# A change to a kernel

A Trainium2 kernel in raw Bass. Each change is traced through the code before it is run; then its result is given, and at the end why.

## The inputs

The reference program's inputs, by name, type and shape:

~~~text
x: float32 [2, 1024, 256]
ctx_768: float32 [2, 64, 192]
L0_xattn_Wq: float32 [256, 256]
L0_xattn_bq: float32 [256]
L0_xattn_Wk: float32 [192, 256]
L0_xattn_bk: float32 [256]
L0_xattn_Wv: float32 [192, 256]
L0_xattn_bv: float32 [256]
L0_xattn_W1: float32 [256, 512]
L0_xattn_b1: float32 [512]
L0_xattn_W2: float32 [512, 256]
L0_xattn_b2: float32 [256]
L0_ffn_wi: float32 [1024, 256]
L0_ffn_bi: float32 [1024]
L0_ffn_wo: float32 [256, 1024]
L0_ffn_bo: float32 [256]
L0_ffn_lora_A: float32 [8, 16, 256]
L0_ffn_lora_B: float32 [8, 1024, 16]
L0_ffn_gate_w: float32 [8, 256]
L0_ffn_gate_b: float32 [8]
L1_xattn_Wq: float32 [256, 256]
L1_xattn_bq: float32 [256]
L1_xattn_Wk: float32 [192, 256]
L1_xattn_bk: float32 [256]
L1_xattn_Wv: float32 [192, 256]
L1_xattn_bv: float32 [256]
L1_ffn_weight: float32 [256, 256]
L1_ffn_disha: float32 [64, 256]
~~~

## The kernel

This version passes the check below. Parts that the changes do not touch are left out, as marked.

~~~python
import numpy as np
import concourse.bass as bass
import concourse.mybir as mybir
F32 = mybir.dt.float32
F32R = mybir.dt.float32r
U32 = mybir.dt.uint32
ALU = mybir.AluOpType
ACT = mybir.ActivationFunctionType
AX = mybir.AxisListType
P = 128
BATCH, SEQ, D = 2, 1024, 256
KEYS, DC = 64, 192
HEADS = 16
HD = D // HEADS
F1 = 512
DFF, EXPERTS, RANK = 1024, 8, 16
T = 256
NT = T // P
NBLK = BATCH * SEQ // T
BPB = SEQ // T
KC = D // P
PAIRS = HEADS // 2
PW = 2 * HD
GPC = P // PW
CK = DC // 2
NF1 = F1 // P
NFF = DFF // P
GA = EXPERTS * RANK + EXPERTS
SROWS = 3 * PW + HEADS
EPS = 1e-5
SCALE = float(HD) ** -0.5
DPAIRS = PAIRS // 2
NDF = NFF // 2
NDH = NF1 // 2
KV_S = PAIRS * P
HPC = HEADS // KC
KV_B = KC * HPC * KEYS
WIDTHS = {"wq": KC * D, "ga": KC * GA, "w1": KC * F1, "w2": NF1 * D, "lb": DFF, "wi": KC * DFF, "wo": NFF * D,
          "wc": KC * D}
CHUNKS = {"wq": KC, "ga": KC, "w1": KC, "w2": NF1, "lb": 1, "wi": KC, "wo": NFF, "wc": KC}
HIGH_ORDER = ["wq", "w1", "w2", "wi", "ga", "lb", "wo", "wc"]
FIRST = [("ident", P), ("cols", 20), ("kmask", 8), ("pmask", 2)]
KEPT = [("ones_pair", PW), ("b2row", D), ("gbrow", EXPERTS), ("eid", P)]
VROWS = [("vmask", D), ("bvrow0", D)]
PASSING = [("bvrow1", D), ("wq1t", KC * D)]
BQ, B1, BI, BK0, BK1, BQ1 = 0, 2, 6, 14, 16, 18
def build(nc, io):
    sb = lambda name, shape, dt=F32: nc.alloc_sbuf_tensor(name, [shape[0], int(np.prod(shape[1:]))], dt)
    sems = {}
    def sem(name):
        if name not in sems:
            sems[name] = nc.alloc_semaphore(name)
        return sems[name]
    def r3(t, a, lo=0, hi=None, rows=P):
        v = t[0:rows, lo:hi] if hi is not None else t[0:rows, lo:]
        return v.rearrange("p (a n) -> p a n", a=a)
    def pair(name, a, width):
        return tuple(r3(sb(f"{name}_{hl}", [P, width], F32R), a) for hl in "hl")
    def here():
        return -(-nc.sbuf_base // 32) * 32
    def over(name, shape, dt, offset):
        return nc.alloc_sbuf_tensor_at(name, [shape[0], int(np.prod(shape[1:]))], dt, offset=offset)
    room = here()
    hid_h = sb("hid_h", [P, NFF * T], F32R)
    hid_l_at = here()
    hid_l = sb("hid_l", [P, NFF * T], F32R)
    r1 = over("r1", [P, NFF * T], F32, hid_l_at)
    HH, HL, R1 = r3(hid_h, NFF), r3(hid_l, NFF), r3(r1, NFF)
    XTC = pair("xtc", KC, KC * T)
    XTD = pair("xtd", KC, KC * T)
    AT = pair("at", 2, 2 * T)
    ET = pair("et", 1, P)
    x2, x3, x4 = (sb(n, [P, NT * D]) for n in ("x2", "x3", "x4"))
    X2, X3, X4 = (r3(t, NT) for t in (x2, x3, x4))
    xn3, xn4 = (sb(n, [P, NT * D]) for n in ("xn3", "xn4"))
    room_end = nc.sbuf_base
    XTF = pair("xtf", KC, KC * T)
    am = sb("am", [P, 3 * T])
    xn2 = sb("xn2", [P, NT * D])
    wh, wl, raw = {}, {}, {}
    for n, width in WIDTHS.items():
        wh[n] = sb(n + "_h", [P, width], F32R)
        at = here()
        wl[n] = sb(n + "_l", [P, width], F32R)
        raw[n] = over("raw_" + n, [P, width], F32, at)
    WH = {n: r3(wh[n], CHUNKS[n]) for n in WIDTHS}
    WL = {n: r3(wl[n], CHUNKS[n]) for n in WIDTHS}
    def views(t, parts):
        out, at = {}, 0
        for n, width in parts:
            out[n] = t[:, at:at + width]
            at += width
        return out
    first = sb("first", [P, sum(n for _, n in FIRST)])
    kept = sb("kept", [P, sum(n for _, n in KEPT)])
    ident, cols, kmask, pmask = (views(first, FIRST)[n] for n, _ in FIRST)
    ones_pair, b2row, gbrow, eid = (views(kept, KEPT)[n] for n, _ in KEPT)
    nbi = sb("nbi", [P, NFF])
    crow = sb("crow", [P, D])
    mhalf = sb("mhalf", [P, NT])
    ks = sb("ks", [SROWS, BATCH * KV_S], F32R)
    KS = r3(ks, BATCH * PAIRS, rows=SROWS)
    kb = sb("kb", [P, BATCH * KV_B], F32R)
    KB = r3(kb, BATCH * KC)
    v0 = sb("v0", [P, BATCH * D])
    g_h, g_l = sb("g_h", [P, KC * P], F32R), sb("g_l", [P, KC * P], F32R)
    G = (r3(g_h, KC), r3(g_l, KC))
    v1_h, v1_l = sb("v1_h", [P, BATCH * D], F32R), sb("v1_l", [P, BATCH * D], F32R)
    V1 = (v1_h, v1_l)
    gb = sb("gb", [P, BATCH * KEYS])
    xin, xr, xmid, xg, xn1 = (sb(n, [P, NT * D]) for n in ("xin", "xr", "xmid", "xg", "xn1"))
    XIN, XMID, XG = r3(xin, NT), r3(xmid, NT), r3(xg, NT)
    XN = {j: r3(t, NT) for j, t in ((1, xn1), (2, xn2), (3, xn3), (4, xn4))}
    XTA = pair("xta", KC, KC * T)
    QU = pair("qu", KC, KC * T)
    OA = pair("oa", KC, KC * T)
    hs_h = sb("hs_h", [P, NF1 * T], F32R)
    hs_at = here()
    hs_l = sb("hs_l", [P, NF1 * T], F32R)
    hs32 = over("hs32", [P, NF1 * T], F32, hs_at)
    HS, HS32 = (r3(hs_h, NF1), r3(hs_l, NF1)), r3(hs32, NF1)
    stack = sb("stack", [SROWS, PAIRS * T], F32R)
    QS = r3(stack, PAIRS, rows=SROWS)
    mx = sb("mx", [P, NT * HEADS])
    MX = r3(mx, NT)
    ex = sb("ex", [P, PAIRS * T])
    EX = r3(ex, PAIRS)
    rec, o32 = sb("rec", [P, KC * T]), sb("o32", [P, KC * T])
    REC, O32 = r3(rec, KC), r3(o32, KC)
    lnst = {j: (sb(f"st{j}", [P, NT * 6]), sb(f"mv{j}", [P, NT * 2]), sb(f"ve{j}", [P, NT]), sb(f"nm{j}", [P, NT]),
                sb(f"rs{j}", [P, NT]), sb(f"nmr{j}", [P, NT])) for j in (1, 2, 3, 4)}
    lg, srt, srtd, srte = (sb(n, [P, NT * EXPERTS]) for n in ("lg", "srt", "srtd", "srte"))
    idx = sb("idx", [P, NT * EXPERTS], U32)
    idxf = sb("idxf", [P, NT * EXPERTS])
    gsum, grec, gnum, gate = (sb(n, [P, NT]) for n in ("gsum", "grec", "gnum", "gate"))
    sc1 = sb("sc1", [P, NT * KEYS])
    SC1 = r3(sc1, NT)
    mx1, sum1, rec1 = (sb(n, [P, NT]) for n in ("mx1", "sum1", "rec1"))
    place = [room]
    def temp(name, shape, dt=F32):
        n = int(np.prod(shape[1:]))
        t = over(name, shape, dt, place[0])
        place[0] += -(-4 * n // 32) * 32
        assert place[0] <= room_end, (name, place[0] - room_end)
        return t
    a1 = temp("a1", [CK, 2 * D + 2 * BATCH * KEYS])
    kv0 = temp("kv0", [CK, 2 * D + 2 * BATCH * 2 * KEYS])
    kv1 = temp("kv1", [CK, 2 * 2 * D])
    vrows = temp("vrows", [P, sum(n for _, n in VROWS)])
    vmask, bvrow0 = (views(vrows, VROWS)[n] for n, _ in VROWS)
    passing = temp("passing", [P, sum(n for _, n in PASSING)])
    bvrow1, wq1t = (views(passing, PASSING)[n] for n, _ in PASSING)
    kt0_h, kt0_l = temp("kt0_h", [P, KC * P], F32R), temp("kt0_l", [P, KC * P], F32R)
    kd_h, kd_l = temp("kd_h", [P, BATCH * KC * P], F32R), temp("kd_l", [P, BATCH * KC * P], F32R)
    kt1 = temp("kt1", [P, KC * P])
    v1 = temp("v1", [P, BATCH * D])
    late = temp("late", [P, 2 * D])
    CTX, CTXD, WK1, WV1 = 2 * D, 2 * D, 0, 2 * D
    dr_kd = [nc.dram_tensor(n, (P, BATCH * KC * P), F32, kind="Internal").ap() for n in ("dr_kdh", "dr_kdl")]
    psT, psI, psS, psP = (nc.alloc_psum_tensor(n, [P, 1024], F32) for n in ("psT", "psI", "psS", "psP"))
    T_, I_, S_, P_ = (lambda k, t=t: t[:, 512 * k:512 * k + 512] for t in (psT, psI, psS, psP))
    as32 = lambda ap: ap.bitcast(F32)
    x_v = io["x"].rearrange("(b p t) d -> b p t d", p=P, t=NT)
    out_v = io["out"].rearrange("(b p t) d -> b p t d", p=P, t=NT)
    S = sem
    block = nc.Block()
    with block:
        @block.sync
        def _(sp):
            def load_x(b):
                if b > 0:
                    sp.wait_ge(S("ln1_xh"), b * NT)
                    sp.wait_ge(S("xres"), b)
                sp.dma_start(XIN, x_v[b]).then_inc(S("x_in"), 16)
            def stack_q(b, r):
                half = (0, 1, 0)[r]
                sp.wait_ge(S("ql" if half else "qh"), (b + 1) * KC)
                for g in range(GPC):
                    dst = stack[PW * r:PW * r + PW, :].rearrange("p (m g n) -> p m g n", m=KC, g=GPC)[:, :, g, :]
                    sp.dma_start(as32(dst), as32(QU[half][PW * g:PW * g + PW, :, :])).then_inc(S(f"qstack{r}"), 16)
            def keys_out(hl):
                sp.wait_ge(S("kd_h" if hl == 0 else "kd_l"), KC)
                sp.dma_start(dr_kd[hl], as32((kd_h, kd_l)[hl][:, :])).then_inc(S(f"kd_out{hl}"), 16)
            def keys_in(hl, r):
                sp.dma_start(as32(ks[PW * r:PW * r + PW, :]).rearrange("p (m g n) -> p m g n", g=GPC, n=P),
                             dr_kd[hl].rearrange("(g p) (m n) -> p m g n", g=GPC, n=P)).then_inc(S("ks"), 16)
            def load(n):
                sp.dma_start(raw[n][:, :], io[n]).then_inc(S("ld_" + n), 16)
            load_x(0)
            sp.dma_start(first[:, :], io["first"]).then_inc(S("ld_first"), 16)
            sp.dma_start(kept[:, :], io["kept"]).then_inc(S("ld_kept"), 16)
            sp.dma_start(kv0[:, :], io["kv0"]).then_inc(S("ld_kv0"), 16)
# ... lines 193 to 220 left out
        def _(pe):
            mm = nc.tensor.matmul
            def three(out, lhs, rhs, chunks, passes=range(3), start=True, stop=True, **kw):
                n = len(chunks)
                for q in passes:
                    a, b = ((0, 0), (1, 0), (0, 1))[q]
                    for k, c in enumerate(chunks):
                        last = mm(out, lhs(a, c), rhs(b, c), start=start and q == 0 and k == 0,
                                  stop=stop and q == 2 and k == n - 1, **kw)
                return last
            def w(name, m, n=P):
                return lambda a, c: (WH, WL)[a][name][:, c, m:m + n]
            def x_of(halves, lo=0, n=T):
                return lambda a, c: halves[a][:, c, lo:lo + n]
            def transposes(j, b, bank):
                for t in range(NT):
                    pe.wait_ge(S(f"ln{j}_xh"), b * NT + t + 1)
                    for c in range(KC):
                        last = nc.tensor.transpose(bank[:, c * T + t * P:c * T + (t + 1) * P],
                                                   XN[j][:, t, c * P:(c + 1) * P], ident)
                last.then_inc(S(f"ln{j}_T"), 1)
            def split_in(j, b):
                pe.wait_ge(S(f"ln{j}_l"), b + 1)
            def a_queries(b):
                if b == 0:
                    pe.wait_ge(S("lo_w"), 1)
                split_in(1, b)
                if b > 0:
                    pe.wait_ge(S("o32"), (b - 1) * KC + 1)
                for m in range(KC):
                    last = three(P_(0)[:, m * T:(m + 1) * T], w("wq", m * P), x_of(XTA), range(KC))
                last.then_inc(S("q_ps"), 1)
            def a_row_scores(b, t, bank=S_):
                if t == 0:
                    pe.wait_ge(S("qh"), (b + 1) * KC)
                    if b % BPB == 0:
                        pe.wait_ge(S(f"kb{b // BPB}"), 1)
                    if b > 0:
                        pe.wait_ge(S("hs"), b * NDH)
                elif b > 0:
                    pe.wait_ge(S("mx"), b * NT + t)
                for m in range(KC):
                    last = mm(bank(m), QU[0][:, m, t * P:(t + 1) * P], KB[:, b // BPB * KC + m, :], start=True, stop=True)
                last.then_inc(S("row_sc"), 1)
            def a_max_transposes(b):
                pe.wait_ge(S("mx"), (b + 1) * NT)
                if b > 0:
                    pe.wait_ge(S("x1"), b)
                for t in range(NT):
                    last = nc.tensor.transpose(P_(1)[0:HEADS, t * P:(t + 1) * P], MX[:, t, :], ident)
                last.then_inc(S("mxT_ps"), 1)
            def a_scores(b, d):
                if d == 0:
                    if b == 0:
                        pe.wait_ge(S("ks"), 16 * 3)
                        pe.wait_ge(S("ks_ind"), 1)
                    for r in range(3):
                        pe.wait_ge(S(f"qstack{r}"), (b + 1) * 16 * GPC)
                    pe.wait_ge(S("mstack"), b + 1)
                if d >= 2:
                    pe.wait_ge(S("ex"), b * DPAIRS + d - 1)
                for k in range(2):
                    last = mm(S_(d % 2)[:, k * T:(k + 1) * T], KS[:, b // BPB * PAIRS + 2 * d + k, :],
                              QS[:, 2 * d + k, :], start=True, stop=True)
                last.then_inc(S("sc"), 1)
            def a_attend(b, m):
                if m == 0 and b % BPB == 0:
                    pe.wait_ge(S("v0_ready"), b // BPB + 1)
                    pe.wait_ge(S("ld_kept"), 16)
                at = b // BPB * D
                for d in (2 * m, 2 * m + 1):
                    pe.wait_ge(S("ex"), b * DPAIRS + d + 1)
                    for c in (2 * d, 2 * d + 1):
                        rows = slice(PW * (c % GPC), PW * (c % GPC) + PW)
                        mm(P_(m)[rows, 0:T], v0[:, at + c * PW:at + (c + 1) * PW], EX[:, c, :], start=True, stop=True)
                        last = mm(P_(m)[rows, T:2 * T], ones_pair, EX[:, c, :], start=True, stop=True)
                last.then_inc(S("pv"), 1)
            def a_hidden(b, u):
                if u == 0:
                    if b == 0:
                        pe.wait_ge(S("lo_w"), 2)
                    pe.wait_ge(S("ol"), (b + 1) * KC)
                for k in range(2):
                    last = three(S_(u)[:, k * T:(k + 1) * T], w("w1", (2 * u + k) * P), x_of(OA), range(KC))
                last.then_inc(S("hs_ps"), 1)
            def a_out(b):
                if b == 0:
                    pe.wait_ge(S("lo_wp"), 1)
                pe.wait_ge(S("hsl"), (b + 1) * NDH)
                for t in range(NT):
                    last = three(P_(1)[:, t * D:(t + 1) * D], x_of(HS, t * P, P), w("w2", 0, D), range(NF1))
                last.then_inc(S("x1_ps"), 1)
            def f_gate(b, h):
                if b == 0:
                    pe.wait_ge(S("lo_w"), 4)
                split_in(2, b)
                if h is not None:
                    pe.wait_ge(S("ql"), (h + 1) * KC)
                for t in range(NT):
                    last = three(P_(0)[:, t * 256:t * 256 + GA], x_of(XTF, t * P, P), w("ga", 0, GA), range(KC))
                last.then_inc(S("ga_ps"), 1)
            def f_lora_transposes(b):
                pe.wait_ge(S("am"), b + 1)
                for k in range(2 * NT):
                    last = nc.tensor.transpose(T_(1)[:, k * P:(k + 1) * P], am[:, k * P:(k + 1) * P], ident)
                last.then_inc(S("amT"), 1)
            def f_base(b, u):
                if u == 0:
                    if b == 0:
                        pe.wait_ge(S("lo_wp"), 2)
                        pe.wait_ge(S("lo_w"), 3)
                    else:
                        pe.wait_ge(S("x2"), b * NT)
                if u >= 2:
                    pe.wait_ge(S("hid"), b * NDF + u - 1)
                for k in range(2):
                    three(I_(u % 2)[:, k * T:(k + 1) * T], w("wi", (2 * u + k) * P), x_of(XTF), range(KC),
                          start=k == 0, stop=False, skip_group_check=True)
            def f_lora(b, u, which, signal):
                for k in range(2):
                    f = 2 * u + k
                    for q, (x, y) in enumerate(((0, 0), (1, 0), (0, 1))):
                        last = mm(I_(u % 2)[:, k * T:(k + 1) * T], (WH, WL)[x]["lb"][:, 0, f * P:(f + 1) * P],
                                  AT[y][:, which, :], start=False, stop=q == 2, skip_group_check=True)
                last.then_inc(S(signal), 1)
            def f_first(b, u):
                if u == 0:
                    if b == 0:
                        pe.wait_ge(S("lo_w"), 5)
                    pe.wait_ge(S("atl"), b + 1)
                f_lora(b, u, 0, "first_ps")
            def f_second(b, u):
                pe.wait_ge(S("r1"), b * NDF + u + 1)
                f_lora(b, u, 1, "second_ps")
            def f_out(b, t, passes=range(3)):
                if t == 0:
                    if b == 0:
                        pe.wait_ge(S("lo_wp"), 4)
                    pe.wait_ge(S("hidl"), (b + 1) * NDF)
                last = three(I_(0)[:, t * D:(t + 1) * D], x_of((HH, HL), t * P, P), w("wo", 0, D), range(NFF), passes)
                if t == NT - 1 and 2 in passes:
                    last.then_inc(S("x2_ps"), 1)
            def c_scores(b):
                split_in(3, b)
                for t in range(NT):
                    last = three(T_(0)[:, t * KEYS:(t + 1) * KEYS], x_of(XTC, t * P, P),
                                 x_of(G, b // BPB * KEYS, KEYS), range(KC))
                last.then_inc(S("sc1_ps"), 1)
            def c_transpose(b):
                pe.wait_ge(S("ex1"), b + 1)
                nc.tensor.transpose(T_(1)[:, 0:P], sc1[:, :], ident).then_inc(S("ex1T"), 1)
            def c_attend(b):
                pe.wait_ge(S("el"), b + 1)
                at = b // BPB * D
                for t in range(NT):
                    rows = slice(t * KEYS, (t + 1) * KEYS)
                    for q, (x, y) in enumerate(((0, 0), (1, 0), (0, 1))):
                        last = mm(T_(t)[:, 0:D], ET[x][rows, 0, :], V1[y][rows, at:at + D], start=q == 0, stop=q == 2)
                last.then_inc(S("p1"), 1)
            def c_linear(b):
                if b == 0:
                    pe.wait_ge(S("lo_w"), 6)
                split_in(4, b)
                for t in range(NT):
                    last = three(T_(0)[:, t * D:(t + 1) * D], x_of(XTD, t * P, P), w("wc", 0, D), range(KC))
                last.then_inc(S("x4_ps"), 1)
            def keys0():
                pe.wait_ge(S("ld_a1"), 16)
                for m in range(KC):
                    for k in range(2):
                        last = mm(I_(0)[:, m * P:(m + 1) * P], a1[:, k * D + m * P:k * D + (m + 1) * P],
                                  a1[:, CTX + k * P:CTX + (k + 1) * P], start=k == 0, stop=k == 1)
                last.then_inc(S("kt0_ps"), 1)
            def values(out, w_at, b):
                for k in range(2):
                    o = CTXD + k * 2 * P + b * P
                    last = mm(out, kv0[:, o:o + P], w_at[:, k * D:(k + 1) * D], start=k == 0, stop=k == 1)
                return last
            def constant_row():
                pe.wait_ge(S("ld_wo"), 16)
                for f in range(NFF):
                    last = mm(T_(0)[:, 0:D], cols[:, BI + f:BI + f + 1].broadcast_to([P, P]),
                              raw["wo"][:, f * D:(f + 1) * D], start=f == 0, stop=f == NFF - 1)
                last.then_inc(S("crow_ps"), 1)
            def keys1():
                pe.wait_ge(S("ld_kv1"), 16)
                for m in range(KC):
                    for k in range(2):
                        last = mm(I_(0)[:, m * P:(m + 1) * P], kv1[:, WK1 + k * D + m * P:WK1 + k * D + (m + 1) * P],
                                  a1[:, CTX + k * P:CTX + (k + 1) * P], start=k == 0, stop=k == 1)
                last.then_inc(S("kt1_ps"), 1)
            def values1():
                for b in range(BATCH):
                    last = values(I_(1)[:, b * D:(b + 1) * D], kv1[:, WV1:WV1 + 2 * D], b)
                last.then_inc(S("v1_ps"), 1)
# ... lines 416 to 428 left out
            def body(a, f, c, h):
                A_, F_, C_, H_ = (v is not None for v in (a, f, c, h))
# ... lines 431 to 527 left out
        def _(act):
            A = nc.scalar.activation
            def normalise(j, b, src):
                act.wait_ge(S(f"ln{j}_nmr"), b + 1)
                for t in range(NT):
                    A(XN[j][:, t, :], src[:, t, :], ACT.Identity, scale=lnst[j][4][:, t:t + 1],
                      bias=lnst[j][5][:, t:t + 1]).then_inc(S(f"ln{j}_xh"), 1)
            def high(j, b, dst, bank):
                act.wait_ge(S(f"ln{j}_T"), b + 1)
                A(dst[0], bank.rearrange("p (c n) -> p c n", c=KC), ACT.Identity).then_inc(S(f"ln{j}_h"), 1)
            def queries(b):
                act.wait_ge(S("q_ps"), b + 1)
                for m in range(KC):
                    A(QU[0][:, m, :], P_(0)[:, m * T:(m + 1) * T], ACT.Identity,
                      bias=cols[:, BQ + m:BQ + m + 1]).then_inc(S("qh"), 1)
            def maxima(b):
                act.wait_ge(S("mxT_ps"), b + 1)
                A(QS[3 * PW:SROWS, :, :], P_(1)[0:HEADS, 0:T].unsqueeze(1).broadcast_to([HEADS, PAIRS, T]),
                  ACT.Identity).then_inc(S("mstack"), 1)
            def exps(b, d):
                act.wait_ge(S("sc"), b * DPAIRS + d + 1)
                A(EX[:, 2 * d:2 * d + 2, :], S_(d % 2).rearrange("p (k n) -> p k n", k=2), ACT.Exp,
                  scale=SCALE).then_inc(S("ex"), 1)
            def attended(b, m):
                act.wait_ge(S("o32"), b * KC + m + 1)
                A(OA[0][:, m, :], O32[:, m, :], ACT.Identity).then_inc(S("oh"), 1)
            def hidden(b, u):
                act.wait_ge(S("hs_ps"), b * NDH + u + 1)
                for k in range(2):
                    c = 2 * u + k
                    last = A(HS32[:, c, :], S_(u)[:, k * T:(k + 1) * T], ACT.Relu, bias=cols[:, B1 + c:B1 + c + 1])
                last.then_inc(S("hs"), 1)
            def hidden_high(b, u):
                act.wait_ge(S("hs"), b * NDH + u + 1)
                A(HS[0][:, 2 * u:2 * u + 2, :], HS32[:, 2 * u:2 * u + 2, :], ACT.Identity).then_inc(S("hsh"), 1)
            def sorted_exps(b):
                act.wait_ge(S("srtd"), b + 1)
                A(srte[:, :], srtd[:, :], ACT.Exp).then_inc(S("srte"), 1)
            def lora_high(b):
                act.wait_ge(S("amT"), b + 1)
                A(AT[0], T_(1).rearrange("p (c n) -> p c n", c=2), ACT.Identity).then_inc(S("ath"), 1)
            def first_relu(b, u):
                act.wait_ge(S("first_ps"), b * NDF + u + 1)
                for k in range(2):
                    f = 2 * u + k
                    last = A(R1[:, f, :], I_(u % 2)[:, k * T:(k + 1) * T], ACT.Relu, bias=cols[:, BI + f:BI + f + 1])
                last.then_inc(S("r1"), 1)
            def sum_high(b, u):
                act.wait_ge(S("hid"), b * NDF + u + 1)
                A(HH[:, 2 * u:2 * u + 2, :], R1[:, 2 * u:2 * u + 2, :], ACT.Identity).then_inc(S("hidh"), 1)
            def weights_exp(b):
                act.wait_ge(S("sc1"), b + 1)
                A(sc1[:, :], sc1[:, :], ACT.Exp).then_inc(S("ex1"), 1)
            def weights_high(b):
                act.wait_ge(S("ex1T"), b + 1)
                A(ET[0][:, 0, :], T_(1)[:, 0:P], ACT.Identity).then_inc(S("eh"), 1)
            def store(b):
                act.wait_ge(S("x4"), b + 1)
                act.dma_start(out_v[b], X4).then_inc(S("stored"), 16)
            def load(n):
                act.dma_start(raw[n][:, :], io[n]).then_inc(S("ld_" + n), 16)
            def high_weights(n):
                act.wait_ge(S("wc_sum" if n == "wc" else "ld_" + n), 1 if n == "wc" else 16)
                A(wh[n][:, :], raw[n][:, :], ACT.Identity).then_inc(S("hi_w"), 1)
            def body(a, f, c, h):
                A_, F_, C_, H_ = (v is not None for v in (a, f, c, h))
# ... lines 594 to 673 left out
            for m in range(KC):
                A(kt0_h[:, m * P:(m + 1) * P], I_(0)[:, m * P:(m + 1) * P], ACT.Identity,
                  bias=cols[:, BK0 + m:BK0 + m + 1]).then_inc(S("kt0_h"), 1)
            normalise(1, 0, XIN)
            high(1, 0, XTA, T_(1))
            queries(0)
            act.wait_ge(S("qh"), KC)
            for g in range(GPC):
                dst = stack[2 * PW:3 * PW, :].rearrange("p (m g n) -> p m g n", m=KC, g=GPC)[:, :, g, :]
                act.dma_start(as32(dst), as32(QU[0][PW * g:PW * g + PW, :, :])).then_inc(S("qstack2"), 16)
            high_weights("w1")
            maxima(0)
# ... lines 686 to 689 left out
        def _(dve):
            V = nc.vector
            SUB, ADD, MULT, MAX = ALU.subtract, ALU.add, ALU.mult, ALU.max
            def norm_stats(j, b, src):
                st, mv, ve, nm = lnst[j][:4]
                for t in range(NT):
                    V.bn_stats(r3(st, NT)[:, t, :], src[:, t, :]).then_inc(S(f"ln{j}_st"), 1)
                mean_var = r3(mv, NT)
                dve.wait_ge(S(f"ln{j}_st"), (b + 1) * NT)
                for t in range(NT):
                    V.bn_aggr(mean_var[:, t, :], r3(st, NT)[:, t, :]).then_inc(S(f"ln{j}_mv"), 1)
                dve.wait_ge(S(f"ln{j}_mv"), (b + 1) * NT)
                V.tensor_scalar(nm[:, :], mean_var[:, :, 0], -1.0, None, MULT).then_inc(S(f"ln{j}_ve"), 1)
                V.tensor_scalar(ve[:, :], mean_var[:, :, 1], EPS, None, ADD).then_inc(S(f"ln{j}_ve"), 1)
            def low(j, b, dst, bank):
                dve.wait_ge(S(f"ln{j}_h"), b + 1)
                V.tensor_tensor(dst[1], bank.rearrange("p (c n) -> p c n", c=KC), as32(dst[0]), SUB).then_inc(
                    S(f"ln{j}_l"), 1)
            def queries_low(b):
                dve.wait_ge(S("qh"), (b + 1) * KC)
                for m in range(KC):
                    V.scalar_tensor_tensor(out=QU[1][:, m, :], in0=P_(0)[:, m * T:(m + 1) * T],
                                           scalar=cols[:, BQ + m:BQ + m + 1], in1=as32(QU[0][:, m, :]),
                                           op0=ADD, op1=SUB).then_inc(S("ql"), 1)
            def row_max(b, t, ps=psS):
                dve.wait_ge(S("row_sc"), b * NT + t + 1)
                V.reduce_max(MX[:, t, :], ps[:, :].rearrange("p (h k) -> p h k", h=HEADS), AX.X).then_inc(S("mx"), 1)
            def attended(b, m):
                dve.wait_ge(S("pv"), b * KC + m + 1)
                V.reciprocal(REC[:, m, :], P_(m)[:, T:2 * T]).then_inc(S("rec"), 1)
                dve.wait_ge(S("rec"), b * KC + m + 1)
                V.tensor_tensor(O32[:, m, :], P_(m)[:, 0:T], REC[:, m, :], MULT).then_inc(S("o32"), 1)
            def first_residual(b):
                dve.wait_ge(S("x1_ps"), b + 1)
                dve.wait_ge(S("xres"), b + 1)
                if b > 0:
                    dve.wait_ge(S("xg"), b)
                V.tensor_tensor(xmid[:, :], P_(1), xr[:, :], ADD).then_inc(S("x1"), 1)
            def experts(b):
# ... lines 729 to 737 left out
                dve.wait_ge(S("srt"), (b + 1) * NT)
                V.tensor_tensor(r3(srtd, NT), srt3, srt3[:, :, 0:1].broadcast_to([P, NT, EXPERTS]), SUB).then_inc(
                    S("srtd"), 1)
                for t in range(NT):
# ... lines 742 to 745 left out
                for q, at in ((0, 0), (1, 2 * T)):
                    for t in range(NT):
                        V.scalar_tensor_tensor(out=am[:, at + t * P:at + (t + 1) * P], in0=eid,
                                               scalar=idxf3[:, t, q:q + 1], in1=ga3[:, t, 0:P],
                                               op0=ALU.is_equal, op1=MULT).then_inc(S("masked"), 1)
                dve.wait_ge(S("masked"), (b + 1) * 2 * NT)
                V.tensor_tensor(am[:, T:2 * T], am[:, 2 * T:3 * T], am[:, 0:T], SUB).then_inc(S("am"), 1)
            def gates(b):
                dve.wait_ge(S("srte"), b + 1)
                e3 = r3(srte, NT)
                V.reduce_sum(gsum[:, :], e3, AX.X).then_inc(S("gsum"), 1)
                V.tensor_tensor(gnum[:, :], e3[:, :, 0], e3[:, :, 1], ADD).then_inc(S("gsum"), 1)
                dve.wait_ge(S("gsum"), (b + 1) * 2)
                V.reciprocal(grec[:, :], gsum[:, :]).then_inc(S("grec"), 1)
                dve.wait_ge(S("grec"), b + 1)
                V.tensor_tensor(gate[:, :], gnum[:, :], grec[:, :], MULT).then_inc(S("gate"), 1)
            def lora_low(b):
                dve.wait_ge(S("ath"), b + 1)
                V.tensor_tensor(AT[1], T_(1).rearrange("p (c n) -> p c n", c=2), as32(AT[0]), SUB).then_inc(S("atl"), 1)
            def hidden_sum(b, u):
                dve.wait_ge(S("second_ps"), b * NDF + u + 1)
                for k in range(2):
                    f = 2 * u + k
                    last = V.scalar_tensor_tensor(out=R1[:, f, :], in0=I_(u % 2)[:, k * T:(k + 1) * T],
                                                  scalar=nbi[:, f:f + 1], in1=R1[:, f, :], op0=MAX, op1=ADD)
                last.then_inc(S("hid"), 1)
            def second_residual(b):
                dve.wait_ge(S("x2_ps"), b + 1)
                dve.wait_ge(S("xg"), b + 1)
                for t in range(NT):
                    V.scalar_tensor_tensor(out=X2[:, t, :], in0=I_(0)[:, t * D:(t + 1) * D], scalar=gate[:, t:t + 1],
                                           in1=XG[:, t, :], op0=MULT, op1=ADD).then_inc(S("x2"), 1)
            def weights_shift(b):
                dve.wait_ge(S("sc1_ps"), b + 1)
                V.tensor_tensor(SC1, T_(0)[:, 0:NT * KEYS].rearrange("p (t k) -> p t k", t=NT),
                                gb[:, b // BPB * KEYS:(b // BPB + 1) * KEYS].unsqueeze(1).broadcast_to([P, NT, KEYS]), ADD).then_inc(S("sc1b"), 1)
                dve.wait_ge(S("sc1b"), b + 1)
                V.reduce_max(mx1[:, :], SC1, AX.X).then_inc(S("mx1"), 1)
                dve.wait_ge(S("mx1"), b + 1)
                V.tensor_tensor(SC1, SC1, mx1[:, :].unsqueeze(2).broadcast_to([P, NT, KEYS]), SUB).then_inc(
                    S("sc1"), 1)
            def weights_sums(b):
                dve.wait_ge(S("ex1"), b + 1)
                V.reduce_sum(sum1[:, :], SC1, AX.X).then_inc(S("sum1"), 1)
                dve.wait_ge(S("sum1"), b + 1)
                V.reciprocal(rec1[:, :], sum1[:, :]).then_inc(S("rec1"), 1)
            def weights_low(b):
                dve.wait_ge(S("eh"), b + 1)
                V.tensor_tensor(ET[1][:, 0, :], T_(1)[:, 0:P], as32(ET[0][:, 0, :]), SUB).then_inc(S("el"), 1)
            def third_residual(b):
                dve.wait_ge(S("p1"), b + 1)
                dve.wait_ge(S("rec1"), b + 1)
                for t in range(NT):
                    V.scalar_tensor_tensor(out=X3[:, t, :], in0=T_(t)[:, 0:D], scalar=rec1[:, t:t + 1],
                                           in1=X2[:, t, :], op0=MULT, op1=ADD).then_inc(S("x3"), 1)
            def fourth_residual(b):
                dve.wait_ge(S("x4_ps"), b + 1)
                if b > 0:
                    dve.wait_ge(S("stored"), b * 16)
                V.tensor_tensor(x4[:, :], T_(0), x3[:, :], ADD).then_inc(S("x4"), 1)
            def body(a, f, c, h):
                A_, F_, C_, H_ = (v is not None for v in (a, f, c, h))
# ... lines 808 to 869 left out
            def low_weights(n, k=0, parts=1):
                dve.wait_ge(S("hi_w"), HIGH_ORDER.index(n) + 1)
                at = slice(k * WIDTHS[n] // parts, (k + 1) * WIDTHS[n] // parts)
                V.tensor_tensor(wl[n][:, at], raw[n][:, at], as32(wh[n][:, at]), SUB).then_inc(S("lo_w"), 1)
            def diagonal(kd, kt, signal):
                for m in range(KC):
                    V.tensor_tensor(
                        kd[:, :].rearrange("p (b m h k) -> p b m h k", b=BATCH, m=KC, h=2)[:, :, m],
                        as32(kt[:, m * P:(m + 1) * P]).rearrange("p (b k) -> p b k", b=BATCH).unsqueeze(2).broadcast_to(
                            [P, BATCH, 2, KEYS]),
                        pmask.unsqueeze(1).unsqueeze(3).broadcast_to([P, BATCH, 2, KEYS]), MULT).then_inc(S(signal), 1)
            def first_values(b, bank):
                dve.wait_ge(S("v0_ps"), BATCH)
                at = slice(b * D, (b + 1) * D)
                V.tensor_tensor(v0[:, at], bank[:, 0:D], bvrow0, ADD).then_inc(S("v0"), 1)
                dve.wait_ge(S("v0"), b + 1)
                V.tensor_tensor(v0[:, at], v0[:, at], vmask, MULT).then_inc(S("v0_ready"), 1)
            def constant():
                dve.wait_ge(S("crow_ps"), 1)
                dve.wait_ge(S("ld_late"), 16)
                V.scalar_tensor_tensor(out=crow[:, :], in0=late[:, 0:D], scalar=2.0, in1=T_(0)[:, 0:D],
                                       op0=MULT, op1=ADD).then_inc(S("crow"), 1)
                dve.wait_ge(S("kt1_ps"), 1)
                V.tensor_tensor(r3(kt1, KC), I_(0)[:, 0:KC * P].rearrange("p (m n) -> p m n", m=KC),
                                cols[:, BK1:BK1 + KC].unsqueeze(2).broadcast_to([P, KC, P]), ADD).then_inc(S("kt1"), 1)
                dve.wait_ge(S("ld_passing"), 16)
                dve.wait_ge(S("v1_ps"), 1)
                V.tensor_tensor(r3(v1, BATCH), I_(1).rearrange("p (b n) -> p b n", b=BATCH),
                                bvrow1.unsqueeze(1).broadcast_to([P, BATCH, D]), ADD).then_inc(S("v1"), 1)
            def folded():
                dve.wait_ge(S("g_h"), 1)
                V.tensor_tensor(g_l[:, :], T_(0)[:, 0:KC * P], as32(g_h[:, :]), SUB).then_inc(S("g_l"), 1)
                dve.wait_ge(S("v1_h"), 1)
                V.tensor_tensor(v1_l[:, :], v1[:, :], as32(v1_h[:, :]), SUB).then_inc(S("v1_l"), 1)
                dve.wait_ge(S("ld_wc"), 16)
                V.tensor_tensor(r3(raw["wc"], KC), r3(raw["wc"], KC),
                                late[:, D:2 * D].unsqueeze(1).broadcast_to([P, KC, D]), ADD).then_inc(S("wc_sum"), 1)
                low_weights("wc")
            V.memset(mhalf[:, :], -0.5).then_inc(S("mhalf"), 1)
            dve.wait_ge(S("x_in"), 16)
            norm_stats(1, 0, XIN)
            low_weights("wq")
            dve.wait_ge(S("kt0_h"), KC)
            for m in range(KC):
                V.scalar_tensor_tensor(out=kt0_l[:, m * P:(m + 1) * P], in0=I_(0)[:, m * P:(m + 1) * P],
                                       scalar=cols[:, BK0 + m:BK0 + m + 1], in1=as32(kt0_h[:, m * P:(m + 1) * P]),
                                       op0=ADD, op1=SUB).then_inc(S("kt0_l"), 1)
            diagonal(kd_h, kt0_h, "kd_h")
            low(1, 0, XTA, T_(1))
            V.tensor_tensor(r3(kb, BATCH * KC)[:, 0:KC, :].rearrange("p m (h k) -> p m h k", h=8),
                            as32(kt0_h[:, :]).rearrange("p (m b k) -> p m b k", m=KC, b=BATCH)[:, :, 0].unsqueeze(
                                2).broadcast_to([P, KC, 8, KEYS]),
                            kmask.unsqueeze(1).unsqueeze(3).broadcast_to([P, KC, 8, KEYS]), MULT).then_inc(S("kb0"), 1)
            dve.wait_ge(S("kt0_l"), KC)
            diagonal(kd_l, kt0_l, "kd_l")
            V.tensor_scalar(nbi[:, :], cols[:, BI:BI + NFF], -1.0, None, MULT).then_inc(S("nbi"), 1)
            queries_low(0)
            row_max(0, 0)
            row_max(0, 1, psI)
            dve.wait_ge(S("ld_vrows"), 16)
            first_values(0, T_(0)[:, 0:D])
            low_weights("w1")
            first_values(1, T_(0)[:, D:2 * D])
            dve.wait_ge(S("nbi"), 1)
            for i in range(NBLK + 2):
                body(i if i < NBLK else None, i - 1 if 1 <= i <= NBLK else None, i - 2 if i >= 2 else None,
                     i + 1 if i + 1 < NBLK else None)
        @block.gpsimd
        def _(pool):
            G_ = nc.gpsimd
            def scale(j, b):
                _, _, ve, nm, rs, nmr = lnst[j]
                pool.wait_ge(S(f"ln{j}_ve"), (b + 1) * 2)
                G_.tensor_tensor(rs[:, :], ve[:, :], mhalf[:, :], ALU.pow).then_inc(S(f"ln{j}_rs"), 1)
                pool.wait_ge(S(f"ln{j}_rs"), b + 1)
                G_.tensor_tensor(nmr[:, :], nm[:, :], rs[:, :], ALU.mult).then_inc(S(f"ln{j}_nmr"), 1)
            def attended_low(b, m):
                pool.wait_ge(S("oh"), b * KC + m + 1)
                G_.tensor_tensor(OA[1][:, m, :], O32[:, m, :], as32(OA[0][:, m, :]), ALU.subtract).then_inc(S("ol"), 1)
            def hidden_low(b, u):
                pool.wait_ge(S("hsh"), b * NDH + u + 1)
                two = slice(2 * u, 2 * u + 2)
                G_.tensor_tensor(HS[1][:, two, :], HS32[:, two, :], as32(HS[0][:, two, :]), ALU.subtract).then_inc(
                    S("hsl"), 1)
            def sum_low(b, u):
                pool.wait_ge(S("hidh"), b * NDF + u + 1)
                two = slice(2 * u, 2 * u + 2)
                G_.tensor_tensor(HL[:, two, :], R1[:, two, :], as32(HH[:, two, :]), ALU.subtract).then_inc(
                    S("hidl"), 1)
            def gated(b):
                pool.wait_ge(S("gate"), b + 1)
                G_.tensor_tensor(XG, crow[:, :].unsqueeze(1).broadcast_to([P, NT, D]),
                                 gate[:, :].unsqueeze(2).broadcast_to([P, NT, D]), ALU.mult).then_inc(S("gc"), 1)
                pool.wait_ge(S("x1"), b + 1)
                pool.wait_ge(S("gc"), b + 1)
                G_.tensor_tensor(xg[:, :], xg[:, :], xmid[:, :], ALU.add).then_inc(S("xg"), 1)
            def residual(b):
                if b > 0:
                    pool.wait_ge(S("x1"), b)
                pool.wait_ge(S("x_in"), (b + 1) * 16)
                G_.tensor_tensor(r3(xr, NT), XIN, b2row.unsqueeze(1).broadcast_to([P, NT, D]), ALU.add).then_inc(
                    S("xres"), 1)
            def body(a, f, c, h):
                A_, F_, C_, H_ = (v is not None for v in (a, f, c, h))
                if H_:
                    scale(1, h)
                if F_:
                    if f == 0:
                        pool.wait_ge(S("crow"), 1)
                    gated(f)
                    sum_low(f, 0)
                    sum_low(f, 1)
                if a == 0:
                    low_weights("w2", 0, 1)
                if A_:
                    attended_low(a, 0)
                    attended_low(a, 1)
                if A_:
                    hidden_low(a, 0)
                    hidden_low(a, 1)
                if a == 0:
                    low_weights("wi", 0, 2)
                if C_:
                    scale(4, c)
                if F_:
                    sum_low(f, 2)
                    sum_low(f, 3)
                if A_:
                    scale(2, a)
                if H_:
                    residual(h)
                if a == 0:
                    pool.wait_ge(S("crow_ps"), 1)
                    low_weights("wo", 0, 2)
                    low_weights("wo", 1, 2)
                if F_:
                    scale(3, f)
            def low_weights(n, k, parts):
                pool.wait_ge(S("hi_w"), HIGH_ORDER.index(n) + 1)
                at = slice(k * WIDTHS[n] // parts, (k + 1) * WIDTHS[n] // parts)
                G_.tensor_tensor(wl[n][:, at], raw[n][:, at], as32(wh[n][:, at]), ALU.subtract).then_inc(S("lo_wp"), 1)
            pool.wait_ge(S("mhalf"), 1)
            scale(1, 0)
            pool.wait_ge(S("ld_kept"), 16)
            residual(0)
            pool.wait_ge(S("ld_first"), 16)
            pool.wait_ge(S("xres"), 1)
            G_.tensor_scalar(ks[3 * PW:SROWS, :].rearrange("p (b h k) -> p b h k", b=BATCH, h=HEADS),
                             ident[0:HEADS, 0:HEADS].unsqueeze(1).unsqueeze(3).broadcast_to(
                                 [HEADS, BATCH, HEADS, KEYS]), -1.0, None, ALU.mult).then_inc(S("ks_ind"), 1)
            pool.wait_ge(S("ks_ind"), 1)
            pool.wait_ge(S("kt0_h"), KC)
            for m in range(KC):
                last = G_.tensor_tensor(
                    KB[:, KC + m, :].rearrange("p (h k) -> p h k", h=8),
                    as32(kt0_h[:, m * P + KEYS:(m + 1) * P]).unsqueeze(1).broadcast_to([P, 8, KEYS]),
                    kmask.unsqueeze(2).broadcast_to([P, 8, KEYS]), ALU.mult)
            last.then_inc(S("kb1"), 1)
            for i in range(NBLK + 2):
                body(i if i < NBLK else None, i - 1 if 1 <= i <= NBLK else None, i - 2 if i >= 2 else None,
                     i + 1 if i + 1 < NBLK else None)
IN = ["x", "a1", "first", "kept", "wq", "kv0", "vrows", "kv1", "passing", "w1", "w2", "ga", "lb", "late", "wi", "wo",
      "wc"]
def kernel(x, ctx_768, **w):
    import concourse.bacc as bacc
    from concourse.bass_utils import run_bass_kernel_spmd
    def rows(a):
        a = np.asarray(a)
        return a.reshape(-1, P, a.shape[1]).transpose(1, 0, 2).reshape(P, -1)
    def crows(a):
        a = np.asarray(a)
        return a.reshape(2, CK, a.shape[1]).transpose(1, 0, 2).reshape(CK, -1)
    def col(v):
        return np.asarray(v).reshape(-1, P).T
    def every(v):
        return np.broadcast_to(np.asarray(v)[None, :], (P, v.shape[0]))
    p, c = np.arange(P), np.arange(D)
    small = {
        "kmask": (p[:, None] // HD == np.arange(8)[None, :]).astype(np.float32),
        "pmask": (p[:, None] // HD % 2 == np.arange(2)[None, :]).astype(np.float32),
        "ident": np.eye(P, dtype=np.float32),
        "vmask": (p[:, None] // KEYS == (c[None, :] // HD) % 2).astype(np.float32),
        "ones_pair": (p[:, None] // KEYS == np.arange(PW)[None, :] // HD).astype(np.float32),
        "eid": np.broadcast_to((p // RANK).astype(np.float32)[None, :], (P, P)),
        "cols": np.concatenate([col(w[n]) for n in ("L0_xattn_bq", "L0_xattn_b1", "L0_ffn_bi", "L0_xattn_bk",
                                                    "L1_xattn_bk", "L1_xattn_bq")], axis=1),
        "b2row": every(w["L0_xattn_b2"]), "gbrow": every(w["L0_ffn_gate_b"]),
        "bvrow0": every(w["L0_xattn_bv"]), "bvrow1": every(w["L1_xattn_bv"]),
        "wq1t": rows(np.asarray(w["L1_xattn_Wq"]).T),
    }
    side = lambda parts: np.concatenate(parts, axis=1)
    ct = np.asarray(ctx_768).reshape(BATCH * KEYS, DC).T.reshape(2, CK, BATCH, KEYS).transpose(1, 0, 2, 3)
    arrays = {
        "x": np.asarray(x).reshape(BATCH * SEQ, D),
        "a1": side([crows(w["L0_xattn_Wk"]), ct.reshape(CK, -1)]),
        "kv0": side([crows(w["L0_xattn_Wv"]), np.concatenate([ct, ct], axis=3).reshape(CK, -1)]),
        "kv1": side([crows(w["L1_xattn_Wk"]), crows(w["L1_xattn_Wv"])]),
        "vrows": side([small[n] for n, _ in VROWS]),
        "first": side([small[n] for n, _ in FIRST]),
        "kept": side([small[n] for n, _ in KEPT]),
        "passing": side([small[n] for n, _ in PASSING]),
        "late": side([every(w["L0_ffn_bo"]), np.concatenate([np.asarray(w["L1_ffn_disha"])] * 2, axis=0)]),
        "wq": rows(w["L0_xattn_Wq"]), "w1": rows(w["L0_xattn_W1"]), "w2": rows(w["L0_xattn_W2"]),
        "ga": rows(np.concatenate([np.asarray(w["L0_ffn_lora_A"]).reshape(EXPERTS * RANK, D),
                                   np.asarray(w["L0_ffn_gate_w"])], axis=0).T),
        "lb": np.asarray(w["L0_ffn_lora_B"]).transpose(0, 2, 1).reshape(EXPERTS * RANK, DFF),
        "wi": rows(np.asarray(w["L0_ffn_wi"]).T), "wo": rows(np.asarray(w["L0_ffn_wo"]).T),
        "wc": rows(np.asarray(w["L1_ffn_weight"]).T),
    }
    nc = bacc.Bacc("TRN2", target_bir_lowering=False, num_devices=1)
    io, feeds = {}, {}
    for n in IN:
        feeds[f"in_{n}"] = np.ascontiguousarray(arrays[n])
        io[n] = nc.dram_tensor(f"in_{n}", feeds[f"in_{n}"].shape, F32, kind="ExternalInput").ap()
    io["out"] = nc.dram_tensor("out", (BATCH * SEQ, D), F32, kind="ExternalOutput").ap()
# ... lines 1085 to 1088 left out
~~~

## The check

Each version is built for the chip and then run in the instruction-level simulator with its race detector on. The run must end, and the outputs must be finite and agree with the reference within bounds. A version can fail by a data race, a semaphore race, a deadlock, NaN or inf, wrong values, a read of memory that it has not written, or a refusal by the build. The simulator fills memory that was never written with NaN and refuses most reads of bytes that still belong to an earlier tile.

## Change 1, to the kernel above

~~~diff
--- before.py
+++ after.py
@@ -33,13 +33,11 @@
 NDF = NFF // 2
 NDH = NF1 // 2
 KV_S = PAIRS * P
-HPC = HEADS // KC
-KV_B = KC * HPC * KEYS
 WIDTHS = {"wq": KC * D, "ga": KC * GA, "w1": KC * F1, "w2": NF1 * D, "lb": DFF, "wi": KC * DFF, "wo": NFF * D,
           "wc": KC * D}
 CHUNKS = {"wq": KC, "ga": KC, "w1": KC, "w2": NF1, "lb": 1, "wi": KC, "wo": NFF, "wc": KC}
 HIGH_ORDER = ["wq", "w1", "w2", "wi", "ga", "lb", "wo", "wc"]
-FIRST = [("ident", P), ("cols", 20), ("kmask", 8), ("pmask", 2)]
+FIRST = [("ident", P), ("cols", 20), ("pmask", 2)]
 KEPT = [("ones_pair", PW), ("b2row", D), ("gbrow", EXPERTS), ("eid", P)]
 VROWS = [("vmask", D), ("bvrow0", D)]
 PASSING = [("bvrow1", D), ("wq1t", KC * D)]
@@ -93,15 +91,15 @@
         return out
     first = sb("first", [P, sum(n for _, n in FIRST)])
     kept = sb("kept", [P, sum(n for _, n in KEPT)])
-    ident, cols, kmask, pmask = (views(first, FIRST)[n] for n, _ in FIRST)
+    ident, cols, pmask = (views(first, FIRST)[n] for n, _ in FIRST)
     ones_pair, b2row, gbrow, eid = (views(kept, KEPT)[n] for n, _ in KEPT)
     nbi = sb("nbi", [P, NFF])
     crow = sb("crow", [P, D])
     mhalf = sb("mhalf", [P, NT])
     ks = sb("ks", [SROWS, BATCH * KV_S], F32R)
     KS = r3(ks, BATCH * PAIRS, rows=SROWS)
-    kb = sb("kb", [P, BATCH * KV_B], F32R)
-    KB = r3(kb, BATCH * KC)
+    kd_h = sb("kd_h", [P, BATCH * KC * P], F32R)
+    KD = r3(kd_h, BATCH * KC)
     v0 = sb("v0", [P, BATCH * D])
     g_h, g_l = sb("g_h", [P, KC * P], F32R), sb("g_l", [P, KC * P], F32R)
     G = (r3(g_h, KC), r3(g_l, KC))
@@ -151,7 +149,7 @@
     passing = temp("passing", [P, sum(n for _, n in PASSING)])
     bvrow1, wq1t = (views(passing, PASSING)[n] for n, _ in PASSING)
     kt0_h, kt0_l = temp("kt0_h", [P, KC * P], F32R), temp("kt0_l", [P, KC * P], F32R)
-    kd_h, kd_l = temp("kd_h", [P, BATCH * KC * P], F32R), temp("kd_l", [P, BATCH * KC * P], F32R)
+    kd_l = temp("kd_l", [P, BATCH * KC * P], F32R)
     kt1 = temp("kt1", [P, KC * P])
     v1 = temp("v1", [P, BATCH * D])
     late = temp("late", [P, 2 * D])
@@ -253,14 +251,17 @@
             def a_row_scores(b, t, bank=S_):
                 if t == 0:
                     pe.wait_ge(S("qh"), (b + 1) * KC)
-                    if b % BPB == 0:
-                        pe.wait_ge(S(f"kb{b // BPB}"), 1)
+                    if b == 0:
+                        pe.wait_ge(S("kd_h"), KC)
                     if b > 0:
                         pe.wait_ge(S("hs"), b * NDH)
                 elif b > 0:
                     pe.wait_ge(S("mx"), b * NT + t)
                 for m in range(KC):
-                    last = mm(bank(m), QU[0][:, m, t * P:(t + 1) * P], KB[:, b // BPB * KC + m, :], start=True, stop=True)
+                    for g in range(GPC):
+                        rows = slice(PW * g, PW * (g + 1))
+                        last = mm(bank(m)[:, g * P:(g + 1) * P], QU[0][rows, m, t * P:(t + 1) * P],
+                                  KD[rows, b // BPB * KC + m, :], start=True, stop=True)
                 last.then_inc(S("row_sc"), 1)
             def a_max_transposes(b):
                 pe.wait_ge(S("mx"), (b + 1) * NT)
@@ -916,10 +917,6 @@
                                        op0=ADD, op1=SUB).then_inc(S("kt0_l"), 1)
             diagonal(kd_h, kt0_h, "kd_h")
             low(1, 0, XTA, T_(1))
-            V.tensor_tensor(r3(kb, BATCH * KC)[:, 0:KC, :].rearrange("p m (h k) -> p m h k", h=8),
-                            as32(kt0_h[:, :]).rearrange("p (m b k) -> p m b k", m=KC, b=BATCH)[:, :, 0].unsqueeze(
-                                2).broadcast_to([P, KC, 8, KEYS]),
-                            kmask.unsqueeze(1).unsqueeze(3).broadcast_to([P, KC, 8, KEYS]), MULT).then_inc(S("kb0"), 1)
             dve.wait_ge(S("kt0_l"), KC)
             diagonal(kd_l, kt0_l, "kd_l")
             V.tensor_scalar(nbi[:, :], cols[:, BI:BI + NFF], -1.0, None, MULT).then_inc(S("nbi"), 1)
@@ -1018,13 +1015,6 @@
                              ident[0:HEADS, 0:HEADS].unsqueeze(1).unsqueeze(3).broadcast_to(
                                  [HEADS, BATCH, HEADS, KEYS]), -1.0, None, ALU.mult).then_inc(S("ks_ind"), 1)
             pool.wait_ge(S("ks_ind"), 1)
-            pool.wait_ge(S("kt0_h"), KC)
-            for m in range(KC):
-                last = G_.tensor_tensor(
-                    KB[:, KC + m, :].rearrange("p (h k) -> p h k", h=8),
-                    as32(kt0_h[:, m * P + KEYS:(m + 1) * P]).unsqueeze(1).broadcast_to([P, 8, KEYS]),
-                    kmask.unsqueeze(2).broadcast_to([P, 8, KEYS]), ALU.mult)
-            last.then_inc(S("kb1"), 1)
             for i in range(NBLK + 2):
                 body(i if i < NBLK else None, i - 1 if 1 <= i <= NBLK else None, i - 2 if i >= 2 else None,
                      i + 1 if i + 1 < NBLK else None)
@@ -1045,7 +1035,6 @@
         return np.broadcast_to(np.asarray(v)[None, :], (P, v.shape[0]))
     p, c = np.arange(P), np.arange(D)
     small = {
-        "kmask": (p[:, None] // HD == np.arange(8)[None, :]).astype(np.float32),
         "pmask": (p[:, None] // HD % 2 == np.arange(2)[None, :]).astype(np.float32),
         "ident": np.eye(P, dtype=np.float32),
         "vmask": (p[:, None] // KEYS == (c[None, :] // HD) % 2).astype(np.float32),
~~~

### Trace

1. The diff, hunk by hunk.
 - Constants: `HPC` and `KV_B` go, and `FIRST` loses `kmask` (158 columns become 150).
 - Buffers: the unpacking loses `kmask`. `kb`/`KB` (2048 columns, 8192 bytes) become a permanent `kd_h` (512 columns, 2048 bytes) with view `KD`.
 - Temps: `kd_h` leaves the overlaid region, so `kd_l`, `kt1`, `v1` and `late` move down 2048 bytes.
 - PE: `a_row_scores` waits on `kd_h` at b=0 instead of `kb0`/`kb1`. Each K=128, N=512 matmul becomes four with K=32, N=128 in `bank(m)`.
 - DVE: the `kb0` product goes.
 - Pool: the `kt0_h` wait and the two `kb1` products go.
 - Host: the `kmask` array goes.

2. Does any printed line still need a removed name? The `kmask` readers were the DVE `kb0` product and the Pool `kb1` product, both removed. `first`, its views and its host array all follow `FIRST`, so `cols` stays at 128:148 and `pmask` lands at 148:150 on both sides. `keys_out` still finds `kd_h` by closure. The printed lines are consistent.

3. Are the bytes of `KD` right? `diagonal(kd_h, kt0_h, "kd_h")` writes column (b, m, h, k) as `kt[p, m*128 + b*64 + k] * pmask[p, h]`, where `pmask` is 1 when `p // 16 % 2 == h`. Row group g holds local heads 2g and 2g+1. The new output column g*128 + h*64 + k is therefore local head 2g+h, key k. `row_max` reads 16 heads of 64 over two banks, and local head 7 (g=3, h=1) lands at 448:512. Block 0 uses index m, and block 4 uses 2+m. The masked rows contribute zero, so the sums equal the old ones. The values are right if the writes land undisturbed.

4. Does PE read `kd_h` before it is written? At b=0, t=0 it waits `kd_h` >= 2. `diagonal` increments once per m, and each increment covers both batches. Later blocks follow on the same PE queue, and nothing rewrites the tensor. This closes on `pe.wait_ge(S("kd_h"), KC)`.

5. Did the old `kb0` wait also guard a PSUM bank? `row_max(0, 1, psI)` shows that the second score tile uses psI, whose bank 0 held the key product. ACT reads it for `kt0_h`, and DVE reads it in the two `kt0_l` operations. DVE issues those operations before `diagonal(kd_h, ...)`, and its queue is strict FIFO. The Trainium skill's VectorE page says a next op does not start until the pipe empties, except for ops that are not held, and it warns that drain is not a visibility fence for a read after write. Here the hazard is an old PSUM read against a later PE write, and the pipe must have consumed that read before the following products finish. ACT's reads are covered by DVE's `kt0_h` wait. The `low(1, 0, XTA, T_(1))` read no longer precedes the signal, but T_(1) is not the score bank, and `a_queries` waits `ln1_l`. No fault follows here.

6. Does the shorter temp list put a live tensor under a new writer? Room offsets: hid_h 0, hid_l 8192, XTC 16384, XTD 20480, AT 24576, ET 28672, end 39936. The temps reach `kt0_l`'s end at 18432. The moved ones are:
 - `kd_l` 18432:20480, in XTC low;
 - `kt1` 20480:21504 and `v1` 21504:23552, in XTD;
 - `late` 23552:25600, in XTD low and AT high.
 The end is 25600, formerly 27648, so space is ample.

7. Is `late` at risk from AT high, which ACT writes in `lora_high(0)`? The half `late[:, D:2*D]` is 24576:25600, exactly the bytes where the second half of old `v1` lay. `folded()` reads `v1` for `v1_l`, then reads this half of `late` for `wc_sum`, both on DVE. AT high is written only after `am`, through `amT`, and `am` comes from DVE `experts`. The placement of `folded` is in `body`, which is left out. The old overlap already needed `v1_l` before that write, and `wc_sum` is two DVE operations later in the same function, so no printed line shows a break. `kd_l` now meets XTC, which is filled only after `x2`; its DMA out must finish before the `ks` data that block 0 needs. That dependence runs through scores, residuals and `x2`.

8. Are the new operands legal? Both operands start at partition 0, 32, 64 or 96 with 32 rows, both are F32R, and the output is 128 partitions by 128 fp32 columns inside one bank. The output starts are 0, 512, 1024 and 1536 bytes. Each matmul has `start=True` and `stop=True`, so clearing the bank's bits harms no open sum. The instructions are legal taken one at a time.

9. Taken together, may the four run at once? For m=0, t=0, b=0 the queue holds g=0 on rows 0:32 to S_(0) columns 0:128, g=1 on rows 32:64 to 128:256, g=2 on rows 64:96 to 256:384, and g=3 on rows 96:128 to 384:512. No wait stands between them, and only the last one increments `row_sc`. These are four row tiles. The skill's TensorE page states that matmuls in distinct row groups run concurrently, starting about 4 ns apart, while N=128 streams for tens of ns, so their output streams overlap. Completing in program order does not keep those streams apart.

10. Where do they write? All four write S_(0) across all 128 partitions, so they share a bank and every quadrant. The skill's PSUM page says that different row tiles cannot access the same PSUM bank at the same time, that software must synchronise them, and that such writes from one tiling mode raised `PSUM_COLLISION` at 4 or more fp32 columns. Disjoint columns do not help, because the clash is by bank and quadrant.

11. Do other row or column tiles here share a bank? `a_attend` uses K=128 and varies the output partitions, which are column tiles, and those may share a bank on disjoint partitions. `c_attend` uses row tiles 0:64 and 64:128 but sends them to `T_(t)`, two banks. Neither has the new pattern. The new code repeats it for m=1, for t=1 in psI, and in the middle block b=4 and the last block b=7.

12. Weighing: names, values, space, key readiness and the moved temps hold on the printed lines. The unordered row-tile writes into one bank occur at the first row-score group on every schedule, before any output. The forecast is a PSUM bank conflict among the four K=32 matmuls. The remaining doubt is whether the detector models two TensorE row tiles as able to overlap.

Verdict before the run: it fails with a data race (chance of passing: 23 in 100).

### Result

The version failed with a data race.

~~~text
PsumBankConflict: PSUM bank conflict (core 0): PE WRITE(psS) and the earlier PE WRITE(psS) both use PSUM bank 4, partitions 0-31, and nothing orders them: the earlier instruction is PE instruction #21 and engine PE is only synchronized with PE instructions through #20. PSUM collision: two Tensor Engine matmuls from different row tiles (stationary operands at SBUF partitions 0 and 32, tiling mode 32x128) write the same PSUM bank quadrant (partitions 0-127 and 0-127) without ordering. The PE array runs different row tiles of one tiling mode concurrently; on trn2 this is NRT error 1004 (PSUM_COLLISION) at 4 or more fp32 columns per matmul and silently wrong sums at 1-2 columns.
Prior Instruction I-263 :  PE Matmult wait:S[kd_h]>=2 out=[dt.float32@psS_set:[[1024, 128], [1, 128]]] in=[dt.float32r@kd_h_set:[[512, 32], [1, 128]], dt.float32r@qu_h_set:[[512, 32], [1, 128]]] start_tensor_calc=True stop_tensor_calc=True tile_size=(32, 128) tile_position=(0, 0) 
Current Instruction I-264 :  PE Matmult out=[dt.float32@psS_set+128:[[1024, 128], [1, 128]]] in=[dt.float32r@kd_h_set+16384:[[512, 32], [1, 128]], dt.float32r@qu_h_set+16384:[[512, 32], [1, 128]]] start_tensor_calc=True stop_tensor_calc=True tile_size=(32, 128) tile_position=(32, 0) 
~~~

## Trying a fix

Steps 9 and 10 found this fault: I-263 (rows 0:32, position (0, 0)) and I-264 (rows 32:64, position (32, 0)) both write bank 4 of `psS`. A repair must make each row tile wait for the completion of the preceding one; `row_max` needs both tiles in its two banks.

~~~diff
--- before.py
+++ after.py
@@ -258,9 +258,13 @@
                 elif b > 0:
                     pe.wait_ge(S("mx"), b * NT + t)
-                for m in range(KC):
-                    for g in range(GPC):
-                        rows = slice(PW * g, PW * (g + 1))
+                for g in range(GPC):
+                    rows = slice(PW * g, PW * (g + 1))
+                    if g > 0:
+                        pe.wait_ge(S("row_tile"), (b * NT + t) * (GPC - 1) + g)
+                    for m in range(KC):
                         last = mm(bank(m)[:, g * P:(g + 1) * P], QU[0][rows, m, t * P:(t + 1) * P],
                                   KD[rows, b // BPB * KC + m, :], start=True, stop=True)
+                    if g < GPC - 1:
+                        last.then_inc(S("row_tile"), 1)
                 last.then_inc(S("row_sc"), 1)
             def a_max_transposes(b):
~~~

Each row group now writes one block in each bank and signals on its last matmul; the next group waits for it, so no two row tiles meet in a bank. Three increments per score tile match (b * NT + t) * (GPC - 1) + g, if the left-out body calls the tiles once and in order. `kb0` and `kb1` freed two semaphores and one is added. The remaining risk is a fault hidden behind the first, chiefly the moved `late` under AT; it appears smaller than the gain. Chance of passing: 87 in 100.

The patched version passed the check.

The run confirms that the ordered row tiles pass with `kd_h` permanent and the temps moved; the patched version was not run on a chip. The patch cures the fault. It gives up the overlap between row tiles. "Bank 4 of `psS`" means PSUM bank 4, the first of the two in `psS`. "must make each row tile wait" is too strong, since separate banks also serve. "`row_max` needs both tiles in its two banks" is wrong too: each `row_max` reads one score tile, whose 16 heads span the two banks of one PSUM tensor. The count assumed the call order in the left-out `body`.

## Why change 1 failed

The deciding rule stands in the message and in the Trainium skill's PSUM page: writes from different row tiles of one tiling mode into one bank and quadrant need ordering, which neither disjoint columns nor PE program order supplies. The passing kernel used all 128 rows, a single row tile, so its two products never formed such a pair. A chip would be harmed too: the page measured error 1004 at 4 or more fp32 columns, and each of these writes has 128. This kernel was not run on a chip.

The trace in hindsight. Two details are wrong, and neither bears on the verdict. Step 7 puts `wc_sum` two DVE operations after `v1_l`, but it is the very next one in `folded()`. Step 9 lists only the four m=0 matmuls and says that the last increments `row_sc`, but in the failing version the increment is on the last of all eight (m=1, g=3). Steps 9 and 10 decided it. The doubt in step 12, whether the detector models overlapping row tiles, is settled by the message. Step 7 rested partly on the left-out `body` for the place of `folded`. The failing run stopped too early to test it; the patched version keeps the moved temps and passed. Step 11 rightly set `c_attend` apart, since its row tiles go to separate banks through `T_(t)`.

To carry over. When a matmul is split along its contraction rows into row tiles of one tiling mode, check that tiles starting at different partitions never write the same PSUM bank and quadrant without ordering, even at disjoint columns.
